# A change to a kernel

A Trainium2 kernel in raw Bass. Each change is traced through the code before it is run; then its result is given, and at the end why.

## The inputs

The reference program's inputs, by name, type and shape:

~~~text
x: float32 [32, 64, 512]
ctx_1024: float32 [32, 1601, 512]
L0_xattn_Wq: float32 [512, 512]
L0_xattn_bq: float32 [512]
L0_xattn_Wk: float32 [512, 512]
L0_xattn_bk: float32 [512]
L0_xattn_Wv: float32 [512, 512]
L0_xattn_bv: float32 [512]
L0_attn_Wq: float32 [512, 512]
L0_attn_Wk: float32 [512, 512]
L0_attn_Wv: float32 [512, 512]
L0_attn_Wo: float32 [512, 512]
L0_attn_bo: float32 [512]
L0_attn_denom_bias: float32 [1, 16, 1, 1]
L0_ffn_W_up: float32 [64, 1024]
L0_ffn_A_up: float32 [64, 64, 32]
L0_ffn_B_up: float32 [64, 64, 32]
L0_ffn_scale_up: float32 [1]
L0_ffn_bias_up: float32 [4096]
L0_ffn_W_down: float32 [64, 4096]
L0_ffn_A_down: float32 [64, 32, 64]
L0_ffn_B_down: float32 [64, 32, 64]
L0_ffn_scale_down: float32 [1]
L0_ffn_bias_down: float32 [1024]
~~~

## The kernel

This version passes the check below. Parts that the changes do not touch are left out, as marked.

~~~python
from contextlib import ExitStack
from math import prod
import concourse.bass as bass
from concourse import mybir
F32 = mybir.dt.float32
U32 = mybir.dt.uint32
ALU = mybir.AluOpType
ACT = mybir.ActivationFunctionType
AX = mybir.AxisListType
SPARE = {}
P = 128
SBUF = 53208
SEQS, SEQ, D, CTX = 32, 64, 512, 1601
DC = D // P
QUADS = SEQS // 4
QROWS = 4 * SEQ
# ... lines 17 to 19 left out
HPC = P // HD
E = 64
D1, F1 = 32, 64
# ... lines 23 to 39 stand in the diff
        arena = ctx.enter_context(nc.sbuf_tensor("arena", [P, SBUF], F32))
        ps = ctx.enter_context(nc.psum_tensor("ps", [P, 8, 512], F32))
        def sem(name):
            return ctx.enter_context(nc.semaphore(name))
        class Area:
            def __init__(self, at, end=SBUF):
                self.at, self.end = at, end
            def __call__(self, *dims, dt=F32):
                n = prod(dims)
                v = arena[:, self.at:self.at + n]
                self.at += n
                assert self.at <= self.end, (self.at, self.end)
                if dt != F32:
                    v = v.bitcast(dt)
                if len(dims) == 1:
                    return v
                names = "abcd"[:len(dims)]
                return v.rearrange(f"p ({' '.join(names)}) -> p {' '.join(names)}",
                                   **{k: d for k, d in zip(names[1:], dims[1:])})
        for n, e in (("pe", nc.tensor), ("dve", nc.vector), ("pool", nc.gpsimd), ("sp", nc.sync)):
# ... lines 60 to 82 stand in the diff
    CREDIT = 8
    def __init__(self, sem, prefix, producers, times=None):
        self.producers, self.times = producers, times or {}
# ... lines 86 to 88 left out
    def start(self, e, who):
        for n in self.producers[who]:
            e.sem_inc(self.sems[n], self.CREDIT)
    def past(self, e, name, count):
        e.wait_ge(self.sems[name], count * self.times.get(name, 1) + self.CREDIT)
def layer_norm_stats(vec, stats, mv, x, S, stat, done, n0):
    for par in range(2):
        vec.bn_stats(stats[:, par, :], x[:, par * D:(par + 1) * D]).then_inc(S[stat], 1)
    S.past(vec, stat, n0 + 1)
    apart(vec, SPARE)
    for par in range(2):
        vec.bn_aggr(mv[:, par, :], stats[:, par, :]).then_inc(S[done], 1)
def layer_norm_rstd(pool, mv, veps, rstd, halves, S, summed, done, n0):
    apart(pool, SPARE)
# ... lines 103 to 109 stand in the diff
    bq_wide = area(DC, P)
    cols = area(2 * DC + 1)
    xt = [area(2 * D) for _ in range(2)]
    xn = [area(2 * D) for _ in range(2)]
    lnt = [area(DC, QROWS) for _ in range(2)]
    stats, mv = area(2, 6), area(2, 2)
    veps, rstd = area(2), area(2)
    x_h = a["x"].rearrange("(q n r) d -> q n (r d)", q=QUADS, r=2)
    TB, QB, RB = 5, 0, 4
    s_w, s_b = sem("pr_w"), sem("pr_b")
    s_x = [sem(f"pr_x{u}") for u in range(2)]
# ... lines 121 to 127 stand in the diff
    with nc.Block() as block:
        @block.sync
        def _(sp):
            for u in range(2):
                sp.dma_start(xt[u], x_h[u, :, :]).then_inc(s_x[u], 16)
            sp.dma_start(wq, a["wq"].rearrange("(c p) d -> p c d", p=P)).then_inc(s_w, 16)
# ... lines 134 to 145 stand in the diff
            pool.memset(halves, -0.5).then_inc(S["half"], 1)
            pool.memset(ident, 0.0).then_inc(S["id0"], 1)
            past(pool, "id0", 1)
            pool.affine_select(out=ident, in_=ident, compare_op=ALU.not_equal, fill=1.0, base=0,
                               pattern=[[-1, P]], channel_multiplier=1).then_inc(S["id"], 1)
            past(pool, "half", 1)
            with pool.Fori(0, QUADS) as n:
                past(pool, "mv", n + 1)
                layer_norm_rstd(pool, mv, veps, rstd, halves, S, "veps", "rstd", n)
        @block.vector
        def _(vec):
            S.start(vec, "dve")
            def normalise(i, u):
                n = i * 2 + u
                vec.wait_ge(s_x[u], i * 16 + 16)
                layer_norm_stats(vec, stats, mv, xt[u], S, "stat", "mv", n)
                past(vec, "rstd", n + 1)
                past(vec, "mv", n + 1)
                past(vec, "t", n - 1)
                for par in range(2):
                    vec.tensor_scalar(xn[u][:, par * D:(par + 1) * D], xt[u][:, par * D:(par + 1) * D],
                                      mv[:, par, 0:1], rstd[:, par:par + 1], ALU.subtract, ALU.mult)\
                       .then_inc(S["xn"], 1)
            def row_biases(n):
# ... lines 170 to 175 stand in the diff
                vec.tensor_copy(bq_wide[:, c, :], bqc[:, c:c + 1].to_broadcast([P, P])).then_inc(S["wide"], 1)
            for m in range(DC):
                past(vec, "fuse", m + 1)
                vec.tensor_copy(wqk[:, m, :], ps[:, m, :]).then_inc(S["fused"], 1)
            past(vec, "col", 1)
            vec.tensor_copy(cols, ps[:, RB, 0:2 * DC + 1]).then_inc(S["cold"], 1)
            past(vec, "cold", 1)
            normalise(0, 1)
            with vec.Fori(0, QUADS // 2 - 1) as i:
                for u in range(2):
                    row_biases(i * 2 + u)
                    normalise(i + 1, u)
            for u in range(2):
                row_biases(QUADS - 2 + u)
        @block.scalar
        def _(act):
            S.start(act, "act")
            def transposed(n, u):
                for par in range(2):
                    act.wait_ge(S["t"], n * 2 + par + 1 + S.CREDIT)
                    past(act, "q", n - 1)
                    act.copy(lnt[u][:, :, par::2], ps[:, TB + par, :].rearrange("p (c n) -> p c n", c=DC))\
                       .then_inc(S["te"], 1)
            def results(n):
                for m in range(DC):
                    act.wait_ge(S["q"], n * DC + m + 1 + S.CREDIT)
                    act.activation(qa[:, m, bass.ds(n * QROWS, QROWS)], ps[:, m, 0:QROWS],
                                   ACT.Identity, bias=cols[:, m:m + 1]).then_inc(S["qe"], 1)
            transposed(0, 0)
            past(act, "cold", 1)
            with act.Fori(0, QUADS // 2 - 1) as i:
                for u in range(2):
                    transposed(i * 2 + u + 1, 1 - u)
                    results(i * 2 + u)
            transposed(QUADS - 1, 1)
            for u in range(2):
                results(QUADS - 2 + u)
        @block.tensor
        def _(pe):
# ... lines 215 to 257 left out
            past(pe, "cold", 1)
            with pe.Fori(0, QUADS // 2 - 1) as i:
                for u in range(2):
                    transposes(i * 2 + u + 1, 1 - u)
                    products(i * 2 + u, u)
# ... lines 263 to 281 stand in the diff
        self.s_w = sem("early_w")
        self.ats, self.x, self.bv = area(DC, QROWS), area(2 * D), area(D)
        self.low_end = area.at
        self.xwv = area(DC, D)
# ... lines 286 to 541 stand in the diff
    expdb = area(HEADS)
    ats = early.ats
    x = [early.x, area(2 * D)]
    x1s = [area(2 * D) for _ in range(2)]
    xn, x3 = area(2 * D), area(2 * D)
# ... lines 547 to 556 left out
    x_h = a["x"].rearrange("(q n r) d -> q n (r d)", q=QUADS, r=2)
    ITEMS = 2 * DC
    SCALE = HD ** -0.5
    HALVES = (slice(0, D), slice(D, 2 * D))
    s_c, s_x = sem("se_c"), [early.s_x, sem("se_x1")]
    s_t, s_out = early.s_t, early.s_out
    S = Signals(sem, "se_", {
        "pe": ("p1", "lt", "q", "k", "v", "s", "pt", "pv", "o"),
# ... lines 565 to 571 stand in the diff
    past = S.past
    with nc.Block() as block:
        @block.sync
        def _(sp):
            S.start(sp, "sp")
            sp.dma_start(x[1], x_h[1, :, :]).then_inc(s_x[1], 16)
            sp.dma_start(bo, a["bo"].to_broadcast([P, D])).then_inc(s_c, 16)
            sp.dma_start(expdb, a["db"].to_broadcast([P, HEADS])).then_inc(s_c, 16)
            sp.dma_start(b_dn, a["b_dn"].to_broadcast([P, 2 * D])).then_inc(s_c, 16)
            for k in range(2):
                r = slice(k * E, (k + 1) * E)
                for n, (up, dn) in enumerate((("a_up", "a_dn"), ("b_up_f", "b_dn_f"))):
                    sp.dma_start(tables["up"][n][r, :, :], a[up][:, k * F1 // 2:(k + 1) * F1 // 2, :])\
                      .then_inc(s_t, 16)
                    sp.dma_start(tables["dn"][n][r, :, :], a[dn][:, k * D1 // 2:(k + 1) * D1 // 2, :])\
                      .then_inc(s_t, 16)
                sp.dma_start(tables["b_up"][r, :], a["b_up"]).then_inc(s_t, 16)
                sp.dma_start(tables["scales"][:, k:k + 1], a[("s_up", "s_dn")[k]].to_broadcast([P, 1]))\
# ... lines 590 to 597 stand in the diff
                      .then_inc(s_x[u], 16)
                past(sp, "x2b", q + 1)
                past(sp, "x3", q + 1)
                for n, tile in (("x2", x2b), ("x3", x3)):
                    sp.dma_start(a[n][bass.ds(q, 1), :, :].rearrange("q n d -> n (q d)"), tile).then_inc(s_out, 16)
                if not final:
                    sp.wait_ge(s_out, (q + 1) * 32)
                    sp.sem_inc(S["stored"], 1)
# ... lines 606 to 610 left out
            for t in range(2):
                sp.dma_start(early.xwv.rearrange("p c e -> p (c e)")[:, t * 2 * D:(t + 1) * 2 * D], a["x3"][t, :, :])\
                  .then_inc(early.s_x3, 16)
            quad(QUADS // 2 - 1, 1, False, True)
            sp.wait_ge(s_t, 14 * 16)
# ... lines 616 to 624 stand in the diff
            pool.affine_select(out=mask, in_=mask, compare_op=ALU.is_ge, fill=MASKED, base=0,
                               pattern=[[-1, P]], channel_multiplier=1).then_inc(S["m0"], 1)
            past(pool, "m0", 2)
            pool.affine_select(out=mask[SEQ:P, 0:SEQ], in_=mask[SEQ:P, 0:SEQ], compare_op=ALU.is_gt,
                               fill=MASKED, base=-1, pattern=[[0, SEQ]], channel_multiplier=0).then_inc(S["m1"], 1)
            def rstd(which, mv, veps, done, n):
                past(pool, mv, n + 1)
# ... lines 632 to 640 stand in the diff
                                       rden[n % 3].unsqueeze(2).to_broadcast([P, HPC, P]), ALU.mult)\
                        .then_inc(S["nrm"], 1)
                if more:
                    rstd(0, "mv", "veps", "rstd", q + 1)
# ... lines 645 to 651 left out
        def _(vec):
            S.start(vec, "dve")
            def front(q, u, i):
                x1 = x1s[u]
                stats, mv, _, rstd = norms[0]
                vec.wait_ge(early.s_bv, 16)
                vec.wait_ge(s_x[u], i * 16 + 16)
# ... lines 659 to 671 left out
            def back(q, u):
                x1 = x1s[u]
                stats, mv, _, rstd = norms[1]
# ... lines 675 to 705 left out
                    vec.tensor_reduce(nmx[n % 3], sc[n % 3], AX.X, ALU.max, negate=True).then_inc(S["mx"], 1)
# ... lines 707 to 745 left out
        def _(act):
# ... lines 747 to 750 left out
            with act.Fori(0, QUADS) as q:
# ... lines 752 to 761 left out
                for n in range(ITEMS + 2):
                    if n < ITEMS:
                        past(act, "mx", q * ITEMS + n + 1)
                        for h in range(HPC):
                            act.activation(sc[n % 3][:, h, :], sc[n % 3][:, h, :], ACT.Exp,
                                           bias=nmx[n % 3][:, h:h + 1],
                                           accum_out=rs[n % 3][:, h:h + 1]).then_inc(S["ex"], 1)
# ... lines 769 to 774 left out
        def _(pe):
# ... lines 776 to 780 left out
            def quad(q, more):
                past(pe, "pte_a", q * (ITEMS // 2))
                past(pe, "pte_d", q * (ITEMS // 2))
                for par in range(2):
                    pe.wait_ge(S["xn"], q * 2 + par + 1 + S.CREDIT)
# ... lines 786 to 790 left out
                for n, bank in (("swq", 2), ("swk", 4)):
                    if n == "swk":
                        past(pe, "r2", q)
                    for m in range(DC):
# ... lines 795 to 798 left out
                        if m % 2:
                            last.then_inc(S["q" if n == "swq" else "k"], 1)
                own = [(pair, c) for pair in range(2) for c in range(DC)]
# ... lines 802 to 808 stand in the diff
                        x = pe.matmul(ps[:, 6 + pair, :], lnt[:, c, pair * P:(pair + 1) * P],
                                      w["swv"][:, c, :], start=c == 0, stop=c == DC - 1)
                        if c == DC - 1:
# ... lines 812 to 815 left out
                for n in range(ITEMS + 3):
                    if n == 0:
                        fill()
                    if n < ITEMS:
                        pair, m = divmod(n, DC)
# ... lines 821 to 838 left out
                    if n >= 3:
                        k = n - 3
                        pair, m = divmod(k, DC)
                        if m == 0:
                            pe.wait_ge(S["ve"], q * 2 + pair + 1 + S.CREDIT)
# ... lines 844 to 854 left out
                for par in range(2):
                    for c in range(DC):
                        last = pe.matmul(ps[:, 4 + par, :], aot[:, c, par::2], w["swo"][:, c, :],
# ... lines 858 to 864 stand in the diff
            pe.wait_ge(early.s_w, 4 * 16)
            with pe.Fori(0, QUADS - 1) as q:
                quad(q, True)
            quad(QUADS - 1, False)
def mixture(nc, sem, area, low, early, ps, a, ident, h_at, tables, out):
    tab_up, tab_dn, wr_up, b_up, scales, iota = (tables[n] for n in ("up", "dn", "wr_up", "b_up", "scales", "iota"))
    T_N = QUADS // 2
    C, R = 4, 32
# ... lines 873 to 878 left out
    xt = area(2, R, D1)
# ... lines 880 to 887 left out
    top, top_i, top_f = area(2, 8), area(2, 8, dt=U32), area(2, 2)
    diff, ex, den, prob = area(2), area(2), area(2), area(2, 2)
# ... lines 890 to 902 left out
    s_fold, s_xt, s_part, s_bias = sem("mo_fold"), sem("mo_xt"), sem("mo_part"), sem("mo_bias")
    s_lge, s_top, s_idx, s_df, s_idf = sem("mo_lge"), sem("mo_top"), sem("mo_idx"), sem("mo_df"), sem("mo_idf")
# ... lines 905 to 910 left out
    def gathered(lv, v, q, hf):
        b = banks_of(v, hf)
        if lv == "up":
            dst = fac[v].rearrange("p (m o) -> p m o", o=F1)[:, :, hf * 32 + 8 * q:hf * 32 + 8 * q + 8]
            src = ps[:, b:b + 2, :].rearrange("p b (o m) -> p (b o) m", o=4)
        else:
            dst = fac[v].rearrange("p (m o) -> p m o", o=D1)[:, :, hf * 16 + 4 * q:hf * 16 + 4 * q + 4]
            src = ps[:, b:b + 2, :].rearrange("p b (o m) -> p (b o) m", o=2)
# ... lines 919 to 923 left out
        def _(sp):
            x3_d, x2_d = a["x3"], a["x2"]
            out_v = out.rearrange("(q n r) d -> q n (r d)", q=QUADS, r=2)
            sp.wait_ge(s_out, QUADS * 32)
            for t in range(2):
                sp.dma_start(wr_dn[t * F1:(t + 1) * F1, :, :], a["wr_dn"]).then_inc(s_wr, 16)
            for T in range(T_N):
                if T + 1 < T_N:
                    sp.wait_ge(s_xt, 2 * T + 2)
                    sp.wait_ge(s_xf, 4 * T + 4)
                    for t in range(2):
                        sp.dma_start(x3s[:, t, :], x3_d[2 * T + 2 + t, :, :]).then_inc(s_x3, 16)
                for t in range(2):
                    sp.dma_start(x2b[:, t, :], x2_d[2 * T + t, :, :]).then_inc(s_x2, 16)
                for t in range(2):
                    sp.wait_ge(s_res, 2 * T + t + 1)
                    sp.dma_start(out_v[2 * T + t, :, :], x2b[:, t, :]).then_inc(s_end, 16)
                sp.wait_ge(s_end, 32 * T + 32)
        @block.gpsimd
        def _(pool):
            for T in range(T_N):
                for s in range(4):
                    for c in range(C):
                        n = c * R + 8 * s
                        pool.wait_ge(s_gelu, 16 * T + 4 * s + c + 1)
                        if T and s == 0 and c == 0:
                            pool.wait_ge(s_res, 2 * T)
                        pool.tensor_copy(hp[:, :, n:n + 8].rearrange("p j n -> p n j"), h[:, n:n + 8, :])\
                            .then_inc(s_hp, 1)
# ... lines 953 to 1263 left out
def kernel(x, ctx_1024, L0_xattn_Wq, L0_xattn_bq, L0_xattn_Wk, L0_xattn_bk, L0_xattn_Wv, L0_xattn_bv,
# ... lines 1265 to 1286 left out
    arrays, a = {}, {}
    for name in _IN:
# ... lines 1289 to 1294 stand in the diff
    program(nc, a, out)
    r = run_bass_kernel_spmd(nc, [arrays], core_ids=[0])
    return r.results[0]["out"].reshape(SEQS, SEQ, D)
~~~

## The check

Each version is built for the chip and then run in the instruction-level simulator with its race detector on. The run must end, and the outputs must be finite and agree with the reference within bounds. A version can fail by a data race, a semaphore race, a deadlock, NaN or inf, wrong values, a read of memory that it has not written, or a refusal by the build. The simulator fills memory that was never written with NaN and refuses most reads of bytes that still belong to an earlier tile.

## Change 1, to the kernel above

~~~diff
--- before.py
+++ after.py
@@ -23,17 +23,11 @@
 FULL = CTX // P
 REST = CTX - FULL * P
 TILES = FULL + 1
-GROUPS = 4
-GT = 4
 MASKED = -3.0e38
 def apart(e, spare):
     e.sem_inc(spare[e.engine], 1)
-def group_tiles(g):
-    return range(GT * g, min(GT * g + GT, TILES))
 def tile_rows(j):
     return P if j < FULL else REST
-def group_cols(g):
-    return sum(tile_rows(j) for j in group_tiles(g))
 def program(nc, a, out):
     ctx = ExitStack()
     with ctx:
@@ -60,23 +54,25 @@
             SPARE[e.engine] = sem("spare_" + n)
         keep = Area(0)
         ident = keep(P)
-        qa = keep(DC, SEQS * SEQ)
         qbias = keep(2 * QUADS)
         halves = keep(2)
+        before_qa = keep.at
+        qa = keep(DC, SEQS * SEQ)
         after_keep = keep.at
         late = Area(after_keep)
         weights = {n: late(DC, D) for n in ("swq", "swk", "swv", "swo")}
         early = Early(sem, Area(SBUF - 9 * D), weights)
-        ct_area = Area(after_keep)
-        ct = [ct_area(2, TILES, D)]
-        prepare_at = ct_area.at
-        ct.append(ct_area(2, TILES, D))
-        s_c = [[sem(f"cr_c{u}{g}") for g in range(GROUPS)] for u in range(2)]
-        prepare(nc, sem, Area(prepare_at), ps, a, ident, qa, qbias, halves, ct, s_c)
-        cross(nc, sem, Area(after_keep, SBUF - 9 * D), ps, a, ident, qa, qbias, ct, s_c, early)
+        ct_area = Area(after_keep, SBUF - 9 * D)
+        slots = [ct_area(2, 7, D) for _ in range(SLOTS)]
+        qs = [ct_area(4 * DC, P) for _ in range(2)]
+        s_c = [sem(f"cr_c{u}") for u in range(SLOTS)]
+        s_qs, s_qd = [sem(f"cr_qs{u}") for u in range(2)], sem("cr_qd")
+        prepare(nc, sem, Area(after_keep + 14 * D, after_keep + 42 * D), ps, a, ident, qa, qbias, halves, slots, qs,
+                s_c, s_qs, s_qd)
+        cross(nc, sem, Area(before_qa, after_keep), ps, a, ident, qbias, slots, qs, s_c, s_qs, s_qd, early)
         tables = {"up": [late(F1 // 2, D1) for _ in range(2)], "dn": [late(D1 // 2, F1) for _ in range(2)],
                   "wr_up": late(8, E), "b_up": late(F1), "scales": late(2), "iota": late(E)}
-        self_attention(nc, sem, Area(late.at, SBUF - 9 * D), ps, a, ident, qa, halves, tables, early)
+        self_attention(nc, sem, Area(late.at, SBUF - 9 * D), ps, a, ident, halves, tables, early)
         mixture(nc, sem, Area(late.at, early.low_end), Area(after_keep), early, ps, a, ident,
                 qa.rearrange("p c n -> p (c n)"), tables, out)
 class Signals:
@@ -103,7 +99,7 @@
     pool.tensor_scalar(veps[:, :], mv[:, :, 1], EPS, None, ALU.add).then_inc(S[summed], 1)
     S.past(pool, summed, n0 + 1)
     pool.tensor_tensor(rstd[:, :], veps[:, :], halves[:, :], ALU.pow).then_inc(S[done], 1)
-def prepare(nc, sem, area, ps, a, ident, qa, qbias, halves, ct, s_c):
+def prepare(nc, sem, area, ps, a, ident, qa, qbias, halves, slots, qs, s_c, s_qs, s_qd):
     wq, wk = area(DC, D), area(DC, D)
     wqk = area(DC, D)
     bqc, bkc = area(DC), area(DC)
@@ -121,7 +117,7 @@
     S = Signals(sem, "pr_", {
         "pe": ("fuse", "col", "t", "q", "r"),
         "act": ("te", "qe"),
-        "dve": ("wide", "fused", "cold", "stat", "mv", "xn", "re"),
+        "dve": ("pad", "wide", "fused", "cold", "stat", "mv", "xn", "re"),
         "pool": ("id0", "id", "half", "veps", "rstd"),
     }, {"stat": 2, "mv": 2, "xn": 2, "t": 2, "te": 2, "q": DC, "qe": DC})
     past = S.past
@@ -134,12 +130,27 @@
             sp.dma_start(wk, a["wk"].rearrange("(c p) d -> p c d", p=P)).then_inc(s_w, 16)
             sp.dma_start(bqc, a["bq"]).then_inc(s_b, 16)
             sp.dma_start(bkc, a["bk"]).then_inc(s_b, 16)
-            with sp.Fori(0, QUADS // 2 - 1) as i:
-                for u in range(2):
-                    past(sp, "xn", i * 2 + u + 1)
-                    sp.dma_start(xt[u], x_h[bass.ds(i * 2 + u + 2, 1), :, :].rearrange("q n d -> n (q d)"))\
-                      .then_inc(s_x[u], 16)
-            load_context(sp, a, ct, s_c, 0, 0)
+            def store_queries(n):
+                past(sp, "qe", n + 1)
+                for pair in range(2):
+                    at = n * QROWS + pair * P
+                    for d in range(4):
+                        sp.dma_start(a["q"][2 * n + pair, :, :, d, :], qa[d * 32:(d + 1) * 32, :, at:at + P])\
+                          .then_inc(s_qd, 16)
+            past(sp, "pad", 1)
+            for n in range(2, QUADS):
+                k, b = divmod(n - 2, 2)
+                load_context(sp, a, slots, s_c, k, (b,))
+                past(sp, "xn", n - 1)
+                sp.dma_start(xt[n % 2], x_h[n, :, :]).then_inc(s_x[n % 2], 16)
+                if n >= 4:
+                    store_queries(n - 4)
+            for n in range(QUADS - 4, QUADS):
+                store_queries(n)
+                if n == QUADS - 4:
+                    sp.wait_ge(s_qd, 8 * 16)
+                    load_queries(sp, a, qs, s_qs, 0)
+                    load_queries(sp, a, qs, s_qs, 1)
         @block.gpsimd
         def _(pool):
             S.start(pool, "pool")
@@ -170,6 +181,7 @@
                 past(vec, "r", n + 1)
                 vec.tensor_tensor(qbias[:, bass.ds(n * 2, 2)], ps[:, RB, 16:18],
                                   cols[:, 2 * DC:2 * DC + 1].to_broadcast([P, 2]), ALU.add).then_inc(S["re"], 1)
+            vec.memset(slots[slot_of(1)][64:P, :, 5, :], 0.0).then_inc(S["pad"], 1)
             normalise(0, 0)
             vec.wait_ge(s_b, 32)
             for c in range(DC):
@@ -263,19 +275,30 @@
             transposes(QUADS - 1, 1)
             for u in range(2):
                 products(QUADS - 2 + u, u)
-def load_context(sp, a, ct, s_c, u, pair):
-    c_main = a["ctx"][:, 0:FULL * P, :].rearrange("s (p j) d -> s p j d", j=FULL)
-    c_rest = a["ctx"][:, FULL * P:CTX, :]
-    for g in range(GROUPS):
-        for b in range(2):
-            seq = pair * 2 + b
-            if g < GROUPS - 1:
-                src = c_main[bass.ds(seq, 1), :, GT * g:GT * (g + 1), :].rearrange("s p j d -> p (s j) d")
-                dst = ct[u][:, b, GT * g:GT * (g + 1), :]
-            else:
-                src = c_rest[bass.ds(seq, 1), :, :].rearrange("s p d -> p (s d)")
-                dst = ct[u][0:REST, b, FULL, :]
-            sp.dma_start(dst, src).then_inc(s_c[u][g], 16)
+GTILES = (7, 6)
+SLOTS = 5
+RING = 8
+STEPS_S = 2 * 16
+PAIRS = SEQS // 2
+def slot_of(k):
+    return (k + 3) % SLOTS
+def context_landed(k):
+    return sum(32 if j % 2 == 0 else 64 for j in range(k % SLOTS, k + 1, SLOTS))
+def load_context(sp, a, slots, s_c, k, seqs=(0, 1)):
+    pair, g = divmod(k, 2)
+    u = slot_of(k)
+    for b in seqs:
+        seq = pair * 2 + b
+        main = a["ctx"][seq, 0:FULL * P, :].rearrange("(p j) d -> p j d", j=FULL)
+        if g == 0:
+            sp.dma_start(slots[u][:, b, 0:7, :], main[:, 0:7, :]).then_inc(s_c[u], 16)
+        else:
+            sp.dma_start(slots[u][:, b, 0:5, :], main[:, 7:FULL, :]).then_inc(s_c[u], 16)
+            sp.dma_start(slots[u][0:REST, b, 5, :], a["ctx"][seq, FULL * P:CTX, :]).then_inc(s_c[u], 16)
+def load_queries(sp, a, qs, s_qs, p):
+    for tb in range(4):
+        sp.dma_start(qs[p % 2][tb * 32:(tb + 1) * 32, :, :],
+                     a["q"][p, :, :, :, :].rearrange("i m d q -> i (m d) q")).then_inc(s_qs[p % 2], 16)
 class Early:
     def __init__(self, sem, area, weights):
         self.weights = weights
@@ -286,256 +309,210 @@
         self.s_x, self.s_bv, self.s_xwv, self.s_x3 = (sem("early_" + n) for n in ("x", "bv", "xwv", "x3"))
         self.s_out = sem("early_out")
         self.s_t = sem("early_t")
+        self.s_ats, self.s_atd = sem("early_ats"), sem("early_atd")
     def load(self, sp, a):
         sp.dma_start(self.xwv, a["xwv"].rearrange("(c p) e -> p c e", p=P)).then_inc(self.s_xwv, 16)
         sp.dma_start(self.x, a["x"].rearrange("(q n r) d -> q n (r d)", q=QUADS, r=2)[0, :, :]).then_inc(self.s_x, 16)
         sp.dma_start(self.bv, a["bv"].to_broadcast([P, D])).then_inc(self.s_bv, 16)
-def cross(nc, sem, area, ps, a, ident, qa, qbias, ct, s_c, early):
-    area(2 * 2 * TILES * D)
-    xt = [area(2, DC, GT * P) for _ in range(2)]
-    qs = [area(DC, P) for _ in range(2)]
-    prob = area(CTX)
-    probt = area(TILES, P)
-    att = area(D)
-    mx, sums = area(GROUPS), area(GROUPS)
-    top, bias = area(1), area(1)
-    total, recip = area(1), area(1)
-    s_fill, s_ea, s_ed = sem("cr_fill"), sem("cr_ea"), sem("cr_ed")
-    s_s, s_pv = sem("cr_s"), sem("cr_pv")
+        sp.dma_start(self.ats, a["at"][0, :, :, :]).then_inc(self.s_ats, 16)
+def cross(nc, sem, zone, ps, a, ident, qbias, slots, qs, s_c, s_qs, s_qd, early):
+    z = zone(RING, 2, 7 * 32)
+    prob = zone(TILES, 4, 32)
+    probt = zone(TILES, P)
+    att = zone(D)
+    att_t = zone(DC, P)
+    mx, sums = zone(4), zone(5)
+    top, bias = zone(1), zone(1)
+    total, recip = zone(1), zone(1)
+    WIDTH = (416, 416, 385, 384)
+    PIECES = ((0, 0, TILES, 32), (1, 0, TILES, 32), (2, 0, FULL, 32), (3, 0, FULL, 32), (2, FULL, TILES, 1))
+    EXPS = len(PIECES)
+    TB, OB, AB = 4, 6, 7
+    s_pad = sem("cr_pad")
+    s_z, s_s, s_pv = sem("cr_z"), sem("cr_s"), sem("cr_pv")
     s_mx, s_top, s_bias = sem("cr_mx"), sem("cr_top"), sem("cr_bias")
     s_exp, s_tot, s_rec = sem("cr_exp"), sem("cr_tot"), sem("cr_rec")
-    s_att, s_at, s_ate, s_qs = sem("cr_att"), sem("cr_at"), sem("cr_ate"), sem("cr_qs")
-    TB, OB, AB = 4, 6, 7
-    PIECES = 2 * DC
-    PTF = GROUPS
-    FILLS = GROUPS * PIECES + PTF
-    PAIRS = SEQS // 2
-    def filled_before(p):
-        return p * FILLS + 2 * PIECES
-    def pair_fills(last):
-        f = [("ctx", g, c, b) for g in range(2 if last else GROUPS) for c in range(DC) for b in range(2)]
-        return f + [("prob", g) for g in range(GROUPS)]
+    s_pt, s_pte = sem("cr_pt"), sem("cr_pte")
+    s_att, s_at, s_ate = sem("cr_att"), sem("cr_at"), sem("cr_ate")
+    s_atd = early.s_atd
+    def quarter(g):
+        return range(4 * g, min(4 * g + 4, TILES))
     with nc.Block() as block:
         @block.sync
         def _(sp):
-            load_context(sp, a, ct, s_c, 1, 1)
-            with sp.Fori(0, PAIRS // 2 - 1) as i:
-                for u in range(2):
-                    sp.wait_ge(s_pv, i * 2 + u + 1)
-                    load_context(sp, a, ct, s_c, u, i * 2 + u + 2)
-            early.load(sp, a)
-            sp.wait_ge(s_pv, PAIRS - 1)
-            for n, w in early.weights.items():
-                sp.dma_start(w, a[n].rearrange("(c p) e -> p c e", p=P)).then_inc(early.s_w, 16)
-        @block.gpsimd
-        def _(pool):
-            for u in range(2):
-                pool.tensor_copy(qs[u], qa[:, :, u * P:(u + 1) * P]).then_inc(s_qs, 1)
-            with pool.Fori(0, PAIRS // 2 - 1) as i:
-                for u in range(2):
-                    pool.wait_ge(s_s, (i * 2 + u + 1) * GROUPS * DC)
-                    pool.tensor_copy(qs[u], qa[:, :, bass.ds((i * 2 + u + 2) * P, P)]).then_inc(s_qs, 1)
-            pool.wait_ge(s_ate, 2)
-            pool.wait_ge(s_qs, PAIRS)
-            pool.tensor_copy(early.ats, qa[:, :, 0:QROWS]).then_inc(s_qs, 1)
-        def fill_bank(k, what):
-            if what[0] == "ctx" and what[1] == GROUPS - 1:
-                return TB + (k - (GROUPS - 1) * PIECES) % 4
-            return TB + k % 2
-        def evacuate(e, copy, p, k, what, s_done):
-            src = ps[:, fill_bank(k, what), :]
-            e.wait_ge(s_fill, filled_before(p) + k + 1)
-            if what[0] == "ctx":
-                _, g, c, b = what
-                e.wait_ge(s_s, p * GROUPS * DC + g * DC + c + 1)
-                w = group_cols((g + 2) % GROUPS)
-                copy(xt[g % 2][:, b, c, 0:w], src[:, 0:w]).then_inc(s_done, 1)
-            else:
-                g = what[1]
-                e.wait_ge(s_pv, p)
-                if g < GROUPS - 1:
-                    copy(probt[:, GT * g:GT * (g + 1), :], src).then_inc(s_done, 1)
-                else:
-                    copy(probt[0:REST, FULL, :], src[0:REST, 0:P]).then_inc(s_done, 1)
-        def first_fills(e, copy, parity, s_done):
-            for k in range(parity, 2 * PIECES, 2):
-                g, c, b = k // PIECES, k % PIECES // 2, k % 2
-                e.wait_ge(s_fill, k + 1)
-                copy(xt[g][:, b, c, :], ps[:, TB + k % 2, :]).then_inc(s_done, 1)
+            def store_attended(p):
+                sp.wait_ge(s_ate, p + 1)
+                sp.dma_start(a["at"][p // 2, :, :, p % 2 * P:(p % 2 + 1) * P], att_t).then_inc(s_atd, 16)
+            sp.wait_ge(s_pad, 1)
+            load_context(sp, a, slots, s_c, 3)
+            load_context(sp, a, slots, s_c, 4)
+            for p in range(PAIRS):
+                if p >= 2:
+                    store_attended(p - 2)
+                if p + 2 < PAIRS:
+                    sp.wait_ge(s_s, STEPS_S * (p + 1))
+                    load_queries(sp, a, qs, s_qs, p + 2)
+                if p == PAIRS - 3:
+                    early.load(sp, a)
+                if 2 * p + 5 < 2 * PAIRS:
+                    sp.wait_ge(s_pv, TILES * p + 7)
+                    load_context(sp, a, slots, s_c, 2 * p + 5)
+                if 2 * p + 6 < 2 * PAIRS:
+                    sp.wait_ge(s_pv, TILES * p + TILES)
+                    load_context(sp, a, slots, s_c, 2 * p + 6)
+                if p == PAIRS - 3:
+                    sp.wait_ge(s_pv, TILES * (PAIRS - 2))
+                    for n in ("swq", "swk", "swv"):
+                        sp.dma_start(early.weights[n], a[n].rearrange("(c p) e -> p c e", p=P)).then_inc(early.s_w, 16)
+                if p == PAIRS - 2:
+                    sp.wait_ge(s_pv, TILES * (PAIRS - 2) + 7)
+                    sp.dma_start(early.weights["swo"], a["swo"].rearrange("(c p) e -> p c e", p=P)).then_inc(early.s_w, 16)
+            store_attended(PAIRS - 2)
+            store_attended(PAIRS - 1)
+        @block.vector
+        def _(vec):
+            def blocks(p, n):
+                g, db = divmod(n, 16)
+                k, at = 2 * p + g, STEPS_S * p + n
+                nt = GTILES[g]
+                if db == 0:
+                    vec.wait_ge(s_c[slot_of(k)], context_landed(k))
+                if at >= RING:
+                    vec.wait_ge(s_s, at - RING + 1)
+                vec.transpose(z[:, at % RING, :, 0:nt * 32].rearrange("p b (j t) -> p b j t", t=32),
+                              slots[slot_of(k)][:, :, 0:nt, db * 32:(db + 1) * 32]).then_inc(s_z, 1)
+            def greatest(p):
+                vec.wait_ge(s_s, STEPS_S * (p + 1))
+                for tb in range(4):
+                    vec.reduce_max(mx[:, tb:tb + 1], ps[:, tb, 0:WIDTH[tb]], AX.X).then_inc(s_mx, 1)
+                vec.wait_ge(s_mx, 4 * p + 4)
+                vec.tensor_reduce(top, mx, AX.X, ALU.max, negate=True).then_inc(s_top, 1)
+                vec.wait_ge(s_top, p + 1)
+                if p:
+                    vec.wait_ge(s_exp, EXPS * p)
+                vec.tensor_scalar(bias, top, qbias[:, p:p + 1], qbias[:, p:p + 1],
+                                  ALU.subtract, ALU.add).then_inc(s_bias, 1)
+            def denominator(p):
+                vec.wait_ge(s_exp, EXPS * (p + 1))
+                vec.reduce_sum(total, sums, AX.X).then_inc(s_tot, 1)
+                vec.wait_ge(s_tot, p + 1)
+                if p:
+                    vec.wait_ge(s_att, p)
+                vec.reciprocal(recip, total).then_inc(s_rec, 1)
+            vec.memset(slots[slot_of(3)][64:P, :, 5, :], 0.0).then_inc(s_pad, 1)
+            vec.wait_ge(s_qd, 64 * 16)
+            vec.memset(prob[:, FULL, 2, :], 0.0).then_inc(s_pad, 1)
+            for p in range(PAIRS):
+                for n in range(STEPS_S):
+                    blocks(p, n)
+                    if p and n == 1:
+                        greatest(p - 1)
+                    if p and n == 12:
+                        denominator(p - 1)
+            greatest(PAIRS - 1)
+            denominator(PAIRS - 1)
         @block.scalar
         def _(act):
-            first_fills(act, act.copy, 0, s_ea)
-            def pair(i, u, last):
-                p = i * 2 + u
-                fills = pair_fills(last)
-                mine = [(k, what) for k, what in enumerate(fills) if k % 2 == 0 and what[0] == "ctx"]
-                late = [f for f in mine if f[1][1] == GROUPS - 1]
-                early = [f for f in mine if f not in late] + late[:2]
-                late = late[2:]
-                for k, what in early:
-                    evacuate(act, act.copy, p, k, what, s_ea)
+            def attended(p):
+                act.wait_ge(s_pv, TILES * (p + 1))
+                act.wait_ge(s_rec, p + 1)
+                if p:
+                    act.wait_ge(s_at, p)
+                act.activation(att, ps[:, OB, :], ACT.Copy, scale=recip[:, 0:1]).then_inc(s_att, 1)
+            def attended_out(p):
+                act.wait_ge(s_at, p + 1)
+                if p:
+                    act.wait_ge(s_atd, 16 * p)
+                act.copy(att_t, ps[:, AB, :].rearrange("p (c n) -> p c n", c=DC)).then_inc(s_ate, 1)
+            act.wait_ge(s_pad, 2)
+            for p in range(PAIRS):
                 act.wait_ge(s_bias, p + 1)
-                act.wait_ge(s_fill, filled_before(p))
-                for g in range(GROUPS):
-                    w = group_cols(g)
-                    act.activation(prob[:, g * GT * P:g * GT * P + w], ps[:, g, 0:w], ACT.Exp,
-                                   bias=bias[:, 0:1], accum_out=sums[:, g:g + 1]).then_inc(s_exp, 1)
-                    if late:
-                        k, what = late.pop(0)
-                        evacuate(act, act.copy, p, k, what, s_ea)
-                for k, what in enumerate(fills):
-                    if k % 2 == 0 and what[0] == "prob":
-                        evacuate(act, act.copy, p, k, what, s_ea)
-                act.wait_ge(s_pv, p + 1)
-                act.wait_ge(s_rec, p + 1)
-                act.wait_ge(s_at, p)
-                act.activation(att, ps[:, OB, :], ACT.Copy, scale=recip[:, 0:1]).then_inc(s_att, 1)
-            for u in range(2):
-                pair(0, u, False)
-            with act.Fori(1, PAIRS // 2 - 1) as i:
-                for u in range(2):
-                    pair(i, u, False)
-            for u in range(2):
-                pair(PAIRS // 2 - 1, u, u == 1)
-        @block.vector
-        def _(vec):
-            first_fills(vec, vec.tensor_copy, 1, s_ed)
-            def attended(p):
-                vec.wait_ge(s_at, p + 1)
-                vec.wait_ge(s_qs, p + 1)
-                vec.tensor_copy(qa[:, :, bass.ds(p * P, P)],
-                                ps[:, AB, :].rearrange("p (c n) -> p c n", c=DC)).then_inc(s_ate, 1)
-            def pair(i, u, last, first):
-                p = i * 2 + u
-                fills = pair_fills(last)
-                def fill_out(g):
-                    for k, what in enumerate(fills):
-                        if k % 2 == 1 and what[0] == "ctx" and what[1] == g:
-                            evacuate(vec, vec.tensor_copy, p, k, what, s_ed)
-                for g in range(GROUPS):
-                    if g < GROUPS - 1:
-                        fill_out(g)
-                    vec.wait_ge(s_s, p * GROUPS * DC + (g + 1) * DC)
-                    vec.reduce_max(mx[:, g:g + 1], ps[:, g, 0:group_cols(g)], AX.X).then_inc(s_mx, 1)
-                    if g == 0 and not first:
-                        attended(p - 1)
-                vec.wait_ge(s_mx, (p + 1) * GROUPS)
-                vec.tensor_reduce(top, mx, AX.X, ALU.max, negate=True).then_inc(s_top, 1)
-                vec.wait_ge(s_top, p + 1)
-                vec.tensor_scalar(bias, top, qbias[:, bass.ds(p, 1)], qbias[:, bass.ds(p, 1)],
-                                  ALU.subtract, ALU.add).then_inc(s_bias, 1)
-                fill_out(GROUPS - 1)
-                for k, what in enumerate(fills):
-                    if k % 2 == 1 and what[0] == "prob":
-                        evacuate(vec, vec.tensor_copy, p, k, what, s_ed)
-                vec.wait_ge(s_exp, (p + 1) * GROUPS)
-                vec.reduce_sum(total, sums, AX.X).then_inc(s_tot, 1)
-                vec.wait_ge(s_tot, p + 1)
-                vec.wait_ge(s_att, p)
-                vec.reciprocal(recip, total).then_inc(s_rec, 1)
-            for u in range(2):
-                pair(0, u, False, u == 0)
-            with vec.Fori(1, PAIRS // 2 - 1) as i:
-                for u in range(2):
-                    pair(i, u, False, False)
-            for u in range(2):
-                pair(PAIRS // 2 - 1, u, u == 1, False)
+                if p:
+                    act.wait_ge(s_tot, p)
+                    act.wait_ge(s_pt, 4 * p)
+                for n, (tb, j0, j1, w) in enumerate(PIECES):
+                    act.activation(prob[:, j0:j1, tb, 0:w],
+                                   ps[:, tb, j0 * 32:(j1 - 1) * 32 + w].rearrange("p (j t) -> p j t", t=w), ACT.Exp,
+                                   bias=bias[:, 0:1], accum_out=sums[:, n:n + 1]).then_inc(s_exp, 1)
+                if p:
+                    attended(p - 1)
+                for g in range(4):
+                    act.wait_ge(s_pt, 4 * p + g + 1)
+                    if p and g == 0:
+                        act.wait_ge(s_pv, TILES * p)
+                    if g < 3:
+                        act.copy(probt[:, 4 * g:4 * g + 4, :], ps[:, TB + g % 2, :].rearrange("p (j n) -> p j n", j=4))\
+                           .then_inc(s_pte, 1)
+                    else:
+                        act.copy(probt[0:96, FULL, :], ps[0:96, TB + 1, 0:P]).then_inc(s_pte, 1)
+                if p:
+                    attended_out(p - 1)
             attended(PAIRS - 1)
+            attended_out(PAIRS - 1)
         @block.tensor
         def _(pe):
-            def free_bank(n, k):
-                if k % 2 == 0:
-                    pe.wait_ge(s_ea, n)
-                else:
-                    pe.wait_ge(s_ed, n)
-            def transpose_group(u, g, c, b, bank):
-                for j in group_tiles(g):
-                    r = tile_rows(j)
-                    at = (j - GT * g) * P
-                    last = pe.transpose(ps[:, bank, at:at + r],
-                                        ct[u][0:r, b, j, c * P:(c + 1) * P], ident[0:r, 0:r])
-                last.then_inc(s_fill, 1)
-            for g in range(2):
-                pe.wait_ge(s_c[0][g], 32)
-                for k in range(PIECES):
-                    n = g * PIECES + k
-                    if n >= 2:
-                        free_bank(n // 2, n)
-                    transpose_group(0, g, k // 2, k % 2, TB + n % 2)
+            def score(p, n):
+                g, db = divmod(n, 16)
+                at = STEPS_S * p + n
+                pe.wait_ge(s_z, at + 1)
+                for tb in range(4):
+                    r = slice(tb * 32, (tb + 1) * 32)
+                    w = 224 if g == 0 else WIDTH[tb] - 224
+                    for b in range(2):
+                        last = pe.matmul(ps[b * SEQ:(b + 1) * SEQ, tb, g * 224:g * 224 + w],
+                                         qs[p % 2][r, db, b * SEQ:(b + 1) * SEQ], z[r, at % RING, b, 0:w],
+                                         start=db == 0, stop=db == 15)
+                last.then_inc(s_s, 1)
+            def transpose_prob(p, g):
+                if g == 0:
+                    pe.wait_ge(s_exp, EXPS * (p + 1))
+                n = 4 * p + g
+                if n >= 2:
+                    pe.wait_ge(s_pte, n - 1)
+                for j in quarter(g):
+                    tbs, at = (4, (j - 4 * g) * P) if j < FULL else (3, 0)
+                    last = pe.transpose(ps[0:tbs * 32, TB + g % 2, at:at + P], prob[:, j, 0:tbs, :].rearrange("p b t -> p (b t)"), ident)
+                last.then_inc(s_pt, 1)
+            def attend(p, j):
+                if j % 4 == 0:
+                    pe.wait_ge(s_pte, 4 * p + j // 4 + 1)
+                if j == 0 and p:
+                    pe.wait_ge(s_att, p)
+                r = tile_rows(j)
+                slot, jj = (slots[slot_of(2 * p)], j) if j < 7 else (slots[slot_of(2 * p + 1)], j - 7)
+                for b in range(2):
+                    last = pe.matmul(ps[b * SEQ:(b + 1) * SEQ, OB, :], probt[0:r, j, b * SEQ:(b + 1) * SEQ],
+                                     slot[0:r, b, jj, :], start=j == 0, stop=j == TILES - 1)
+                last.then_inc(s_pv, 1)
             def transpose_attended(p):
                 pe.wait_ge(s_att, p + 1)
-                pe.wait_ge(s_ate, p)
+                if p:
+                    pe.wait_ge(s_ate, p)
                 for c in range(DC):
                     last = pe.transpose(ps[:, AB, c * P:(c + 1) * P], att[:, c * P:(c + 1) * P], ident)
                 last.then_inc(s_at, 1)
-            def pair(i, u, last, first):
-                p = i * 2 + u
-                half = p * (FILLS // 2) + PIECES
-                pe.wait_ge(s_qs, p + 1)
-                k = 0
-                for g in range(GROUPS):
-                    w = group_cols(g)
-                    ahead = (g + 2) % GROUPS
-                    if g < 2:
-                        pe.wait_ge(s_c[u][ahead], i * 32 + 32)
-                    elif not last:
-                        nxt = (i if u == 0 else i + 1)
-                        pe.wait_ge(s_c[1 - u][ahead], nxt * 32 + 32)
-                    for c in range(DC):
-                        done = half + (g - 2) * DC + c + 1
-                        pe.wait_ge(s_ea, done)
-                        pe.wait_ge(s_ed, done)
-                        for b in range(2):
-                            x = pe.matmul(ps[b * SEQ:(b + 1) * SEQ, g, 0:w], qs[u][:, c, b * SEQ:(b + 1) * SEQ],
-                                          xt[g % 2][:, b, c, 0:w], start=c == 0, stop=c == DC - 1)
-                        x.then_inc(s_s, 1)
-                        if g < GROUPS - 1:
-                            transposed = [c]
-                        else:
-                            transposed = range(DC) if c == DC - 1 else []
-                        if g >= 2 and last:
-                            transposed = []
-                        for ct_c in transposed:
-                            for b in range(2):
-                                bank = fill_bank(k, ("ctx", g))
-                                if bank < TB + 2 and (g < GROUPS - 1 or k < (GROUPS - 1) * PIECES + 2):
-                                    free_bank(half + k // 2, k)
-                                elif k >= (GROUPS - 1) * PIECES + 4:
-                                    free_bank(half + k // 2 - 1, k)
-                                elif bank == AB and not first:
-                                    pe.wait_ge(s_ate, p)
-                                transpose_group(u if g < 2 else 1 - u, ahead, ct_c, b, bank)
-                                k += 1
-                    if g == 0 and not first:
-                        transpose_attended(p - 1)
-                def transpose_prob(g):
-                    pe.wait_ge(s_exp, p * GROUPS + g + 1)
-                    free_bank(half + (k + g) // 2, k + g)
-                    for j in group_tiles(g):
-                        r = tile_rows(j)
-                        x = pe.transpose(ps[0:r, TB + (k + g) % 2, (j - GT * g) * P:(j - GT * g + 1) * P],
-                                         prob[:, j * P:j * P + r], ident)
-                    x.then_inc(s_fill, 1)
-                transpose_prob(0)
-                for g in range(GROUPS):
-                    if g < GROUPS - 1:
-                        transpose_prob(g + 1)
-                    pe.wait_ge(s_ed if (k + g) % 2 else s_ea, half + (k + g) // 2 + 1)
-                    for j in group_tiles(g):
-                        r = tile_rows(j)
-                        for b in range(2):
-                            x = pe.matmul(ps[b * SEQ:(b + 1) * SEQ, OB, :], probt[0:r, j, b * SEQ:(b + 1) * SEQ],
-                                          ct[u][0:r, b, j, :], start=j == 0, stop=j == TILES - 1)
-                x.then_inc(s_pv, 1)
-            for u in range(2):
-                pair(0, u, False, u == 0)
-            with pe.Fori(1, PAIRS // 2 - 1) as i:
-                for u in range(2):
-                    pair(i, u, False, False)
-            for u in range(2):
-                pair(PAIRS // 2 - 1, u, u == 1, False)
+            for p in range(PAIRS):
+                pe.wait_ge(s_qs[p % 2], 64 * (p // 2 + 1))
+                if p:
+                    pe.wait_ge(s_exp, EXPS * p)
+                for n in range(STEPS_S):
+                    if p and n in (0, 1, 3, 5):
+                        transpose_prob(p - 1, (0, 1, 3, 5).index(n))
+                    if p >= 2 and n == 6:
+                        transpose_attended(p - 2)
+                    if p and n >= 9 and (n - 9) % 3 == 0 and (n - 9) // 3 < 7:
+                        attend(p - 1, (n - 9) // 3)
+                    score(p, n)
+                if p:
+                    for j in range(7, TILES):
+                        attend(p - 1, j)
+            for g in range(4):
+                transpose_prob(PAIRS - 1, g)
+            transpose_attended(PAIRS - 2)
+            for j in range(TILES):
+                attend(PAIRS - 1, j)
             transpose_attended(PAIRS - 1)
-def self_attention(nc, sem, area, ps, a, ident, qa, halves, tables, early):
+def self_attention(nc, sem, area, ps, a, ident, halves, tables, early):
     w = {"xwv": early.xwv, **early.weights}
     bv, bo = early.bv, area(D)
     mask = area(P)
@@ -565,7 +542,7 @@
         "act": ("edb", "lte", "ke", "ex", "pte_a"),
         "dve": ("r1", "x1b", "stat", "mv", "xn", "qe", "ve", "sm", "mx", "den", "rd", "pte_d", "pve", "r2", "x2",
                 "stat2", "mv2", "x2b", "x3"),
-        "pool": ("kd0", "m0", "m1", "ats", "veps", "rstd", "nrm", "veps2", "rstd2"),
+        "pool": ("kd0", "m0", "m1", "veps", "rstd", "nrm", "veps2", "rstd2"),
         "sp": ("stored",),
     }, {"p1": 2, "lt": 2, "lte": 2, "q": 2, "k": 2, "v": 2, "qe": 2, "ve": 2, "o": 2, "ke": DC * HPC, "ex": HPC,
         "r1": 2, "x1b": 2, "stat": 2, "mv": 2, "xn": 2, "r2": 2, "x2": 2, "stat2": 2, "mv2": 2, "x3": 2})
@@ -590,8 +567,13 @@
                   .then_inc(s_t, 16)
             sp.dma_start(tables["wr_up"], a["wr_up"].rearrange("(c p) e -> p c e", p=P)).then_inc(s_t, 16)
             sp.dma_start(tables["iota"], a["iota"].to_broadcast([P, E])).then_inc(s_t, 16)
+            sp.wait_ge(early.s_atd, PAIRS * 16)
             def quad(i, u, more, final=False):
                 q = i * 2 + u
+                if not final:
+                    past(sp, "p1", q + 1)
+                    sp.dma_start(ats, a["at"][bass.ds(q + 1, 1), :, :, :].rearrange("q p c n -> p (q c) n"))\
+                      .then_inc(early.s_ats, 16)
                 if more:
                     past(sp, "r1", q + 1)
                     sp.dma_start(x[u], x_h[bass.ds(q + 2, 1), :, :].rearrange("q n d -> n (q d)"))\
@@ -616,9 +598,6 @@
         @block.gpsimd
         def _(pool):
             S.start(pool, "pool")
-            def stage_attended(q):
-                pool.tensor_copy(ats, qa[:, :, bass.ds(q * QROWS, QROWS)]).then_inc(S["ats"], 1)
-            pool.sem_inc(S["ats"], 1)
             pool.memset(kd, 0.0).then_inc(S["kd0"], 1)
             pool.memset(mask, 0.0).then_inc(S["m0"], 1)
             past(pool, "m0", 1)
@@ -632,9 +611,6 @@
                 _, m, ve, r = norms[which]
                 layer_norm_rstd(pool, m, ve, r, halves, S, veps, done, n)
             def quad(q, more):
-                if more:
-                    past(pool, "p1", q + 1)
-                    stage_attended(q + 1)
                 for n in range(ITEMS):
                     past(pool, "rd", q * ITEMS + n + 1)
                     pool.tensor_tensor(sc[n % 3], sc[n % 3],
@@ -802,7 +778,7 @@
                 ahead = [(par, c) for par in range(2) for c in range(DC)] if more else []
                 past(pe, "qe", q + 1)
                 if more:
-                    past(pe, "ats", q + 2)
+                    pe.wait_ge(early.s_ats, q * 16 + 32)
                 def fill():
                     nonlocal own, ahead
                     for pair, c in own[0:3]:
@@ -858,7 +834,7 @@
                                          start=c == 0, stop=c == DC - 1)
                     last.then_inc(S["o"], 1)
             pe.wait_ge(early.s_xwv, 16)
-            past(pe, "ats", 1)
+            pe.wait_ge(early.s_ats, 16)
             for par in range(2):
                 for c in range(DC):
                     values(par, c)
@@ -1289,6 +1265,8 @@
         v = np.ascontiguousarray(laid[name])
         arrays[name] = v
         a[name] = nc.dram_tensor(name, v.shape, mybir.dt.from_np(v.dtype), kind="ExternalInput").ap()
+    a["q"] = nc.dram_tensor("q_n", (SEQS // 2, 32, DC, 4, P), F32, kind="Internal").ap()
+    a["at"] = nc.dram_tensor("at_n", (QUADS, P, DC, QROWS), F32, kind="Internal").ap()
     for name in ("x2", "x3"):
         a[name] = nc.dram_tensor(name + "_n", (QUADS, P, 2 * D), F32, kind="Internal").ap()
     out = nc.dram_tensor("out", (SEQS * SEQ, D), F32, kind="ExternalOutput").ap()
~~~

### Trace

1. The hunks in order.
   - Helpers `GROUPS`, `GT`, `group_tiles` and `group_cols` go.
   - `program`: `qa` moves behind `before_qa`. Five context `slots`, two `qs` and semaphores `s_c[5]`, `s_qs[2]`, `s_qd` are new. `prepare` gets a bounded area, and `cross` gets qa's space.
   - `prepare`: signal `pad`, a pad memset, context loads among the x loads, `store_queries` to DRAM `a["q"]`, and `load_queries`.
   - `load_context` is rewritten, `context_landed` and `slot_of` are new; `Early` gains `s_ats` and `s_atd`.
   - `cross` is rewritten: 32x32 vector transposes into ring `z`, row-tiled scores in banks 0-3, probability transposes in banks 4-5, output in bank 6, transposed output in bank 7, and results to DRAM `a["at"]`.
   - `self_attention`: `ats` comes by DMA rather than from the pool engine. `kernel`: two Internal DRAM tensors.

2. Space, in floats. `keep` is 128+16+2 = 146, so `before_qa` = 146 and `after_keep` = 146+8192 = 8338. Slots take 5*7168 = 35840, to 44178; `qs` takes 4096, to 48274. The limit is 53208-4608 = 48600, so 326 floats (1304 bytes) remain.
   `prepare` has 14336: wq, wk and wqk 6144; biases 8; bq_wide 512; cols 9; xt, xn and lnt 6144; small ones 20. The sum is 12837.
   `cross` has 8192: z 3584, prob 1664, probt 1664, att 512, att_t 512, small 13. The sum is 7949. All fit.

3. Do the early context loads hit prepare's scratch? That scratch is `after_keep + 14 * D` to `+ 42 * D`, exactly slots 1 and 2. `slot_of(k)` = (k+3)%5 gives 3, 4, 0 for k = 0, 1, 2. These are disjoint. k = 3 and 4 go to slots 1 and 2 only in the next block.

4. Rest tile: REST = 1601-1536 = 65. Rows 64..127 of tile 5 are zeroed in slot 4 (k=1) and slot 1 (k=3) before the DMA, with waits on `pad` and `s_pad`. Slots 3, 0 and 2 first take k = 0, 2, 4, which fill seven tiles. So no unwritten row is transposed. Scores use `WIDTH` 416, 416, 385, 384, so only row 64 of the last 64 rows counts. `prob[:, FULL, 2, :]` is cleared first, and piece `(2, FULL, TILES, 1)` then writes column 0. Closed.

5. Context counts: even k gives 2 DMAs (32), odd k gives 4 (64). `context_landed(5)` = 32+64 = 96 on slot 3. Load 5 is issued after `s_pv` >= 7, behind attend(0,6), which itself follows the vector wait for k=0. Each wait demands every increment then issued on that slot's semaphore. Closed.

6. Query layout: qa row `d*32+i`, chunk m, is dimension m*128+d*32+i. `a["q"][pair, i, m, d, q]` is reloaded as `(m d)`, so `qs[.., db, ..]` with db = 4m+d matches `z` block db. The four `tb` copies match the four row groups. Row tiles write different banks, as the Trainium skill's PSUM page demands. The `start` of g=1 clears bits in the bank, but group g=0 has ended and keeps its data. Values agree.

7. Cross trips. PE p=0 runs 32 scores. Vector at p=1, n=1 runs `greatest(0)`; ACT exps bring `s_exp` to 5, and PE p=1 waits 5. `transpose_prob(0, 0..3)` runs at n=0, 1, 3, 5; index 2 waits `s_pte` >= 1, index 3 waits 2. attend(0,0..6) follows at n=9..27, and tiles 7..12 at the end, giving `s_pv` = 13.
   In PE p=2, scores 0 to 15 use k=4 and from 16 use k=5, loaded after `s_pv` >= 7. `transpose_attended(0)` at n=6 needs `s_att` >= 1, which ACT gives after `s_pv` >= 13 and `s_rec` >= 1. `attended_out(0)` then lets sp store pair 0.
   A middle trip, p=8: sp's `store_attended(6)` waits `s_ate` >= 7, supplied around PE p=8, n=6. Is there a cycle? Loads for p=8 (k = 16, 17) were issued in sp trips 5 and 6, so none appears.
   Last: at sp p=13, k=31 goes to slot 4. swq, swk and swv (6144 floats) lie in slot 0, whose last k is 27, freed at `s_pv` >= 182. swo reaches into slot 1, last k=28, freed at 189. Closed.

8. Reuse of single buffers: `bias` waits `s_exp`, `sums` waits `s_tot`, `recip` waits `s_att`, bank 6 waits `s_att`, bank 7 waits `s_ate`, and `att_t` waits `s_atd` >= 16p when exactly p stores have been issued. All are whole counts.

9. qa's bytes become `z`, `prob` and so on while query stores may still be in flight. `vec.wait_ge(s_qd, 64 * 16)` stands before the first write there; 8 quads * 2 pairs * 4 DMAs = 64, a full count. ACT waits `s_pad` >= 2, which follows. Closed.

10. The other wait on `s_qd`: sp issues stores 0, 1, 2, 3 for n = 4..7 and then store 4, each 8 DMAs on `s_qd`. Nothing waits on `s_qd` between them; `past(sp, "qe", n + 1)` orders ACT's writes before each store. After store 4 comes `sp.wait_ge(s_qd, 8 * 16)`, then `load_queries(.., 0)` and `(.., 1)`, which read pairs 0 and 1, written by store 0.
    Can only store 0 supply the 128? By then 40 DMAs carrying 640 increments have been issued on that semaphore. The threshold is one fifth of them, so increments of stores 1 to 4 can meet it.

11. Does being on one sync queue make the first 128 those of store 0? The Trainium skill's DMA page says completion is not FIFO per issuing engine, and that two DMAs in flight sharing a semaphore can satisfy a count before the earlier one has landed. Each source spans 32 partitions, so one DMA's 16 parts come from independent engines. HWDGE may also post the unused engines' part of an increment at once. Store 0 was issued long before and will usually have landed, but no wait establishes it. The reads of `a["q"][0]` and `[1]` are therefore ordered after their writes only by an ambiguous count. This does not close.

12. Remaining semaphores. `s_qs[u]` gets 64 per load, and load p+2 follows `s_s` of pair p, after PE's wait on that buffer. `early.s_ats`: 16 at first, then `q * 16 + 32`, each next load after `p1`. `sp.wait_ge(early.s_atd, PAIRS * 16)` is full. `early.load` reads `a["at"][0]` at p=13 after `s_ate` >= 12, which ACT reached only past `s_atd` >= 176, so quad 0 has landed. Only step 10's wait is partial.

13. Weighing: space, layout, ring, slots and progress all hold. The one fault is `sp.wait_ge(s_qd, 8 * 16)` with 40 DMAs issued on that semaphore, a wait that different increments can meet. It is met in `prepare`, before anything later. The same gap could be named a DRAM race on `a["q"]`, but the wait is its root. A pass remains possible if the detector takes one queue's increments as ordered. The forecast is a semaphore race.

Verdict before the run: it fails with a semaphore race (chance of passing: 33 in 100).

### Result

The version passed the check. It also gave the right result on a Trainium2 chip.

## Why change 1 passed

A near version failed with a data race:

~~~text
RaceCondition: Serialization hazard (Pool instruction with Q7 core 4 writing SBUF partitions 64-79 then Pool instruction with Q7 core 0 writing SBUF partitions 64-79): the earlier instruction is Pool instruction #8 and engine Pool is only synchronized with Pool instructions through #6 when the current instruction issues; two Q7 cores both reading, or both writing, the same 16 SBUF partitions at the same time can corrupt data and hang the Pool engine (seen on trn2 hardware). Make the Pool engine wait for the earlier instruction's completion before it issues the current one.
Earlier instruction:
[cut]
~~~

From that version to this one (the hunks that bear on the fault; 4 others are left out):

~~~diff
--- before.py
+++ after.py
@@ -160,5 +160,4 @@
             pool.affine_select(out=ident, in_=ident, compare_op=ALU.not_equal, fill=1.0, base=0,
                                pattern=[[-1, P]], channel_multiplier=1).then_inc(S["id"], 1)
-            pool.memset(slots[slot_of(1)][64:P, :, 5, :], 0.0).then_inc(S["pad"], 1)
             past(pool, "half", 1)
             with pool.Fori(0, QUADS) as n:
@@ -183,4 +182,5 @@
                 vec.tensor_tensor(qbias[:, bass.ds(n * 2, 2)], ps[:, RB, 16:18],
                                   cols[:, 2 * DC:2 * DC + 1].to_broadcast([P, 2]), ALU.add).then_inc(S["re"], 1)
+            vec.memset(slots[slot_of(1)][64:P, :, 5, :], 0.0).then_inc(S["pad"], 1)
             normalise(0, 0)
             vec.wait_ge(s_b, 32)
~~~

The pad memset is where it could most easily have broken. `vec.memset(slots[slot_of(1)][64:P, :, 5, :], 0.0)` runs on the vector engine. In the near version the Pool engine ran it directly after `affine_select` on `ident`.

In a Pool compute instruction, the Q7 cores are counted from the operand's start partition. `ident` starts at 0, so core 4 serves partitions 64-79; the pad starts at 64, so core 0 serves them. That is the message's order: core 4, then core 0. Pool #8 is likely the `affine_select`: `past(pool, "id0", 1)` had covered the memset before it, and no wait on `"id"` followed. The bytes differ; the message's rule concerns partitions.

On the vector engine no Q7 core is involved, and `past(sp, "pad", 1)` still orders the memset before the loads.

The forecast risk, `sp.wait_ge(s_qd, 8 * 16)`, likely holds because store 0 has already landed. The load of x quad 5 is issued after store 0. `past(sp, "xn", n - 1)` at n = 7 requires quad 5 normalised, hence that load's full count, before store 3. The Trainium skill's DMA page says each engine's semaphore increment lands only after that engine's earlier writes, across its queues. How the checker credits this is not shown.

The trace in hindsight. Step 11 went wrong: "no wait establishes it". It assumed that only `s_qd` could show store 0 landed. In the sync loop, store 0 is issued at n = 4, x quad 5 at n = 5, and at n = 7 `past(sp, "xn", n - 1)` demands six normalised quads. `vec.wait_ge(s_x[u], i * 16 + 16)` for quad 5 is 48, after exactly three loads on `s_x[1]`, because quad 7 is loaded only afterwards. Those 128-partition loads use 16 engines, and the page that step 11 cited supplies the ordering of each increment. Step 10 counted 40 DMAs correctly but omitted this chain. By it, all 128 increments of store 0 are in before store 3 is issued, so step 10's "increments of stores 1 to 4 can meet it" names no real stand-in for store 0, and step 13's fault falls.

Step 4 closed the pad by its bytes and the later loads; no step asked why a memset starting at partition 64 was safe on its engine. The trace named no second separate fault.

To carry over. When a partial DMA count looks ambiguous, follow other full-count waits on later DMAs of the same queue and the same engines before calling it a race; and when a change adds a fill starting at a nonzero partition, check its engine, since consecutive Pool instructions whose different start partitions put two Q7 cores both reading, or both writing, the same 16 partitions need a completion wait or an explicit drain between them.
